# A change to a kernel

A Trainium2 kernel in raw Bass. Each change is traced through the code before it is run; then its result is given, and at the end why.

## The inputs

From the reference program:

~~~python
kernel_name = 'mk_macaron_d1_jaxref_r4_7a5e9a'
_drawn_inputs = setup_inputs
def setup_inputs(seed: int=0):
    np.random.seed(seed)
    _w = jnp.asarray
    def _L0_attn_setup():
        import jax, jax.numpy as jnp
        import numpy as np
        DIM = 256
        NUM_HEADS = 16
        DIM_HEAD = DIM // NUM_HEADS
        def _softmax(logits, axis=-1):
            logits = logits - jnp.max(logits, axis=axis, keepdims=True)
            e = jnp.exp(logits)
            return e / jnp.sum(e, axis=axis, keepdims=True)
        key = jax.random.key(seed)
        kx, kq, kk, kv, ko = jax.random.split(key, 5)
        s = 1.0 / np.sqrt(DIM)
        return {'x': jax.random.normal(kx, (4, 512, DIM), dtype=jnp.float32), 'Wq': jax.random.uniform(kq, (DIM, DIM), jnp.float32, -s, s), 'Wk': jax.random.uniform(kk, (DIM, DIM), jnp.float32, -s, s), 'Wv': jax.random.uniform(kv, (DIM, DIM), jnp.float32, -s, s), 'Wo': jax.random.uniform(ko, (DIM, DIM), jnp.float32, -s, s)}
    _L0_attn_in = _L0_attn_setup()
    def _L0_ffn_setup():
        import jax, jax.numpy as jnp
        import numpy as np
        BLOCK = 16
        _GRID = jnp.array([0.0, 0.5, 1.0, 1.5, 2.0, 3.0, 4.0, 6.0], dtype=jnp.float32)
        _MID = jnp.array([0.25, 0.75, 1.25, 1.75, 2.5, 3.5, 5.0], dtype=jnp.float32)
        def fp4_quant_dequant(x):
            shape = x.shape
            xb = x.reshape(shape[:-1] + (shape[-1] // BLOCK, BLOCK))
            scale = jnp.max(jnp.abs(xb), axis=-1, keepdims=True) / 6.0
            scale = jnp.maximum(scale, jnp.float32(1e-12))
            xn = xb / scale
            idx = jnp.searchsorted(_MID, jnp.abs(xn))
            q = _GRID[idx] * jnp.sign(xn) * scale
            return q.reshape(shape)
        def fp4_linear(x, w):
            xq = fp4_quant_dequant(x)
            wq = fp4_quant_dequant(w)
            return jnp.einsum('bsk,nk->bsn', xq, wq)
        key = jax.random.key(seed)
        k1, k2, k3, k4 = jax.random.split(key, 4)
        H, I = (256, 704)
        x = jax.random.normal(k1, (4, 1024, H), dtype=jnp.float32)
        w_gate = jax.random.normal(k2, (I, H), dtype=jnp.float32) * 0.02
        w_up = jax.random.normal(k3, (I, H), dtype=jnp.float32) * 0.02
        w_down = jax.random.normal(k4, (H, I), dtype=jnp.float32) * 0.02
        return {'x': x, 'w_gate': w_gate, 'w_up': w_up, 'w_down': w_down}
    _L0_ffn_in = _L0_ffn_setup()
    _d = {'L0_attn_x': _L0_attn_in['x'], 'L0_attn_Wq': _L0_attn_in['Wq'], 'L0_attn_Wk': _L0_attn_in['Wk'], 'L0_attn_Wv': _L0_attn_in['Wv'], 'L0_attn_Wo': _L0_attn_in['Wo'], 'L0_ffn_w_gate': _L0_ffn_in['w_gate'], 'L0_ffn_w_up': _L0_ffn_in['w_up'], 'L0_ffn_w_down': _L0_ffn_in['w_down']}
    _x0 = _d['L0_attn_x']
    _d['L0_attn_x'] = jax.random.normal(jax.random.fold_in(jax.random.key(seed), 1), (8, 1024, 256), dtype=_x0.dtype)
    del _x0
    return _d
def setup_inputs(seed=0):
    import zlib
    import numpy as np
    out = dict(_drawn_inputs(seed))
    spreads = {}
    factors = {'L0_attn_Wq': 5.036, 'L0_attn_Wk': 4.892}
    for name, (base, spread) in spreads.items():
        noise = np.random.default_rng([zlib.crc32(name.encode()), seed]).standard_normal(out[name].shape)
        drawn = base * np.exp(spread * noise) if base else spread * noise
        out[name] = jnp.asarray(drawn.astype(out[name].dtype))
    for name, factor in factors.items():
        out[name] = (out[name] * factor).astype(out[name].dtype)
    return out
~~~

## The kernel

This version passes the check below. Parts that the changes do not touch are left out, as marked.

~~~python
import numpy as np
import concourse.bass as bass
from concourse import mybir
from contextlib import ExitStack
F32 = mybir.dt.float32
BF16 = mybir.dt.bfloat16
F32R = mybir.dt.float32r
U32 = mybir.dt.uint32
ALU = mybir.AluOpType
ACT = mybir.ActivationFunctionType
AX = mybir.AxisListType
P = 128
BATCH, SEQ, DIM = 8, 1024, 256
HIDDEN = 704
HEADS, DH = 16, 16
ROWS = BATCH * SEQ
TILES = ROWS // P
SEQ_TILES = SEQ // P
KD = DIM // P
KH = -(-HIDDEN // P)
LAST_H = HIDDEN - (KH - 1) * P
# ... lines 22 to 24 left out
CHUNK = 512
# ... lines 26 to 32 left out
GROUP = 4
GROUPS = HEADS // GROUP
STACK = 6 * DH
STACK_MAX = STACK + 2
VCOLS = DH + 1
VPAD = 32
RING = 4
# ... lines 40 to 48 left out
def build(nc, x_in, wq_in, wk_in, wv_in, wo_in, wg_in, wu_in, wd_in, y_out):
    V, S, G, T = nc.vector, nc.scalar, nc.gpsimd, nc.tensor
    top = ExitStack()
    with top:
        def sem(name):
            return top.enter_context(nc.semaphore(name))
        def sb(ctx, name, shape, dt):
            return ctx.enter_context(nc.sbuf_tensor(name, shape, dt))
        bank = [top.enter_context(nc.psum_tensor(f"bank{i}", [P, CHUNK], F32)) for i in range(4)]
# ... lines 58 to 60 left out
            return [sb(ctx, f"{name}_{part}", shape, F32R) for part in ("hi", "lo")]
        wguT = split_weight(top, "wguT", [P, KD, 2 * HIDDEN])
        wdT = split_weight(top, "wdT", [P, KH, DIM])
        woT = split_weight(top, "woT", [P, KD, DIM])
        ident = sb(top, "ident", [P, P], F32)
        neg_ident = sb(top, "neg_ident", [P, P], F32R)
        ident_bf = sb(top, "ident_bf", [P, P], BF16)
        mask_qk = sb(top, "mask_qk", [P, GROUP, P], BF16)
        mask_kq = sb(top, "mask_kq", [P, P], BF16)
# ... lines 70 to 75 stand in the diff
        v_ones = nc.dram_tensor("v_ones", [TILES, P, HEADS, VCOLS], F32, kind="Internal").ap()
        max_rows = nc.dram_tensor("max_rows", [BATCH * GROUPS, 2, GROUP * SEQ], BF16, kind="Internal").ap()
        attn_rows = nc.dram_tensor("attn_rows", [ROWS, DIM], F32, kind="Internal").ap()
        x_view = x_in.rearrange("b (t p) d -> p (b t) d", p=P)
        y_view = y_out.rearrange("b (t p) d -> p (b t) d", p=P)
        x_loaded = [sem(f"x_loaded{i}") for i in range(BATCH)]
        with ExitStack() as ctx:
            raw = [sb(ctx, "raw_gate", [P, KH, DIM], F32), sb(ctx, "raw_up", [P, KH, DIM], F32),
                   sb(ctx, "raw_down", [P, KD, HIDDEN], F32)]
            raw_qkvo = sb(ctx, "raw_qkvo", [P, 4, KD, DIM], F32)
            WN = KH * DIM
# ... lines 87 to 89 left out
            mm = sb(ctx, "w_magic", [P, WN], F32)
            uu = sb(ctx, "w_u", [P, WN], F32)
            zeroed, consts, negated, w_step, w_rec, w_over, w_fp4, w_ready, w_tp, w_hi, w_rest, w_lo = (
                sem(n) for n in ("w_zeroed", "consts", "negated", "w_step", "w_rec", "w_over", "w_fp4", "w_ready",
                                 "w_tp", "w_hi", "w_rest", "w_lo"))
            w_loaded = [sem(f"w_loaded{i}") for i in range(4)]
# ... lines 96 to 110 left out
            for o in range(KD):
                for n in range(KH):
                    cols = P if n < KH - 1 else LAST_H
# ... lines 114 to 120 left out
                def _(sp):
                    sp.wait_ge(zeroed, 1)
                    for w, src in enumerate((wg_in, wu_in)):
                        full = (KH - 1) * P
                        sp.dma_start(raw[w][:, 0:KH - 1, :],
                                     src[0:full, :].rearrange("(n p) k -> p n k", p=P)).then_inc(w_loaded[w], 16)
                        sp.dma_start(raw[w][0:LAST_H, KH - 1, :], src[full:HIDDEN, :]).then_inc(w_loaded[w], 16)
                    sp.dma_start(raw[2][:, :, :], wd_in.rearrange("(o p) n -> p o n", p=P)).then_inc(w_loaded[2], 16)
                    for w, src in enumerate((wq_in, wk_in, wv_in, wo_in)):
                        sp.dma_start(raw_qkvo[:, w, :, :],
                                     src.rearrange("(o p) k -> p o k", p=P)).then_inc(w_loaded[3], 16)
                    for b in range(BATCH):
                        t = slice(b * SEQ_TILES, (b + 1) * SEQ_TILES)
                        sp.dma_start(xs[:, t, :], x_view[:, t, :]).then_inc(x_loaded[b], 16)
# ... lines 135 to 236 left out
                def _(act):
                    def copy(q, part, ready, copied):
                        act.wait_ge(ready, q + 1)
                        for slot, (_, _, dst, cols, rows) in enumerate(fours[q]):
                            last = S.copy(dst[part], place(q, slot, cols, rows))
                        last.then_inc(copied, 1)
                    for q in range(len(fours)):
                        copy(q, 0, w_tp, w_hi)
                        if q:
                            copy(q - 1, 1, w_rest, w_lo)
                    copy(len(fours) - 1, 1, w_rest, w_lo)
# ... lines 248 to 251 left out
        def feed_forward(phase, store):
# ... lines 253 to 255 left out
            with ExitStack() as ctx:
# ... lines 257 to 298 left out
                with nc.Block() as block:
# ... lines 300 to 458 left out
                    def _(pe):
# ... lines 460 to 467 left out
                        def step(i, par):
# ... lines 469 to 491 left out
                            if ok(i - 2):
                                done(pe, "hT_hi", i - 2)
                                for at, rows, src, dst in HT_PIECES:
                                    last = T.matmul(hT_ps[at][0:rows, src], neg_ident[0:rows, 0:rows],
                                                    hT[0][0:rows, par, dst], start=False, stop=True,
                                                    skip_group_check=True)
# ... lines 498 to 507 left out
                                last.then_inc(s["down"], 1)
                        steps(pe, step)
                    if store:
                        @block.sync
                        def _(sp):
                            with sp.Fori(0, TILES // 2) as it:
                                sp.wait_ge(s["resid"], it * 2 + (base + 2))
# ... lines 515 to 520 stand in the diff
        v_out = [sem(f"qkv_v_out{i}") for i in range(2)]
        def project_qkv():
            s = qkv_sem
            CT = CHUNK // P
            CHUNKS = ROWS // CHUNK
            with ExitStack() as ctx:
                stats = sb(ctx, "qkv_stats", [P, CT, 6], F32)
# ... lines 528 to 531 left out
                zT = [sb(ctx, f"qkv_zT_{part}", [P, 2, KD, CHUNK], F32R) for part in ("hi", "lo")]
# ... lines 533 to 538 left out
                def done(eng, name, c):
                    if isinstance(c, int) and c < 0:
                        return
                    eng.wait_ge(s[name], c + 1)
                def part_done(eng, name, c, j, per):
                    if isinstance(c, int) and c < 0:
                        return
# ... lines 546 to 557 stand in the diff
                    return flat(xs[:, bass.ds(c * CT + t, 1), :])
                with nc.Block() as block:
                    @block.vector
                    def _(dve):
                        def step(c, par, turn):
                            def rests(js):
                                for j in js:
# ... lines 565 to 582 left out
                            if has(c + 1):
                                done(dve, "zT_hi", c + 1)
                                for k in range(KD):
                                    last = V.tensor_tensor(zT[1][:, 1 - par, k, :], zT_ps[:, k, :],
# ... lines 587 to 654 left out
                    def _(act):
                        act.wait_ge(s["ones"], 1)
                        def step(c, par, turn):
                            def highs(js):
                                for j in js:
                                    part_done(act, "qk", c, j, 4)
                                    S.copy(parts[:, par, j, 0, :], qk_ps[j][:, :]).then_inc(s["hi"], 1)
                            if has(c):
                                if not (isinstance(c, int) and c < 2):
                                    act.wait_ge(parts_out[par], turn * 64)
                                    act.wait_ge(v_out[par], turn * 16)
# ... lines 666 to 671 left out
                            if has(c):
                                for j in range(2):
                                    part_done(act, "rest", c, j, 4)
                                    S.copy(parts[:, par, j, 1, :], rest[:, par, j, :]).then_inc(s["mid"], 1)
                                highs((2, 3))
                                for j in range(2, 4):
                                    part_done(act, "rest", c, j, 4)
                                    S.copy(parts[:, par, j, 1, :], rest[:, par, j, :]).then_inc(s["mid"], 1)
# ... lines 680 to 686 left out
                    def _(sp):
                        def step(c, par, turn):
                            if not has(c):
                                return
                            done(sp, "lo", c * 4 + 3)
                            for j in range(4):
                                m = (j % 2) * P
                                sp.dma_start(qk_parts[j // 2][:, m:m + P, bass.ds(c * CHUNK, CHUNK)]
                                             .rearrange("a p c -> p a c"), parts[:, par, j, :, :]
                                             ).then_inc(parts_out[par], 16)
                            done(sp, "v_sb", c * 2 + 1)
# ... lines 698 to 713 stand in the diff
            STEPS = [(0, t) for t in range(4)] + [(1, t) for t in range(8)]
            NS = len(STEPS)
            widths = [CHUNK - max(0, t - 4 * j) * P for j, t in STEPS]
            UNITS = []
# ... lines 718 to 733 stand in the diff
                mT = sb(ctx, "mT", [GROUP * SEQ_TILES, 2, P], BF16)
                o_sb = sb(ctx, "o_sb", [P, CHUNK], F32)
# ... lines 736 to 742 stand in the diff
                    if isinstance(value, int) and value <= 0:
                        return
                    eng.wait_ge(s[name], value)
                def groups(eng, group):
                    for g in range(GROUPS):
                        group(0, g, False)
                    with eng.Fori(1, BATCH - 1) as b:
# ... lines 750 to 753 left out
                LAST = (BATCH - 1, GROUPS - 1)
                def later(b, g, ahead, last):
                    if last and g + ahead >= GROUPS:
                        return None
                    return b + (g + ahead) // GROUPS, (g + ahead) % GROUPS
                def before(b, g):
                    if g:
                        return b, g - 1
                    return None if isinstance(b, int) and b == 0 else (b - 1, GROUPS - 1)
# ... lines 763 to 783 stand in the diff
                            once(sp, "m_lo", n, 1)
                            once(sp, "m_hi", n, 1)
                            slot = max_rows[bass.ds(n, 1), :, :].rearrange("o a c -> (o a) c")
# ... lines 787 to 793 stand in the diff
                            once(sp, "ao", n2, 1)
# ... lines 795 to 815 stand in the diff
                            sp.wait_ge(ao_stored[j], 16 * NG)
                    def loaded(eng, b, g):
# ... lines 818 to 854 stand in the diff
                                              skip_group_check=True)
# ... lines 856 to 862 stand in the diff
                            for name in ("probsA", "probsB"):
                                once(pe, name, n * NS, i + 1)
# ... lines 865 to 932 stand in the diff
                            for i, w in enumerate(widths):
                                for pair, (sc, pr) in enumerate(pairs):
                                    once(act, sc, n * NS, i + 1)
                                    once(act, "pv", n * NS, i - 1)
                                    S.activation(probs[:, pair, i % 2, :, 0:w], scores[pair][:, :, 0:w], ACT.Exp,
                                                 scale=DH ** -0.5).then_inc(s[pr], 1)
                                if i == 0 and prev:
# ... lines 940 to 1011 stand in the diff
        a_loaded = [sem(f"a_loaded{i}") for i in range(A_RING)]
        def project_out():
            s = out_sem
            CT = CHUNK // P
            CHUNKS = ROWS // CHUNK
            with ExitStack() as ctx:
                a = sb(ctx, "out_a", [P, A_RING, CT, DIM], F32)
                aT = [sb(ctx, f"out_aT_{part}", [P, 2, KD, CHUNK], F32R) for part in ("hi", "lo")]
                aT_ps = wide
                proj_ps = (bank[0:2], bank[2:4])
                def done(eng, name, c):
                    if isinstance(c, int) and c < 0:
                        return
                    eng.wait_ge(s[name], c + 1)
                def has(c):
                    return not isinstance(c, int) or 0 <= c < CHUNKS
                def chunks(eng, step):
                    for c in range(-1, A_RING):
                        step(c, c % A_RING, c // A_RING)
                    with eng.Fori(1, CHUNKS // A_RING - 1) as turn:
                        for n in range(A_RING):
                            step(turn * A_RING + n, n, turn)
                    for c in range(CHUNKS - A_RING, CHUNKS):
                        step(c, c % A_RING, c // A_RING)
                with nc.Block() as block:
                    @block.sync
                    def _(sp):
                        def step(c, r, turn):
                            if has(c):
                                done(sp, "aT", c - A_RING)
                                sp.dma_start(a[:, r, :, :], attn_rows[bass.ds(c * CHUNK, CHUNK), :]
                                             .rearrange("(t p) c -> p t c", p=P)).then_inc(a_loaded[r], 16)
                        chunks(sp, step)
                    @block.tensor
                    def _(pe):
                        def step(c, r, turn):
# ... lines 1048 to 1068 left out
                    def _(act):
                        def step(c, r, turn):
                            if has(c + 1):
                                buf = (r + 1) % 2
                                done(act, "proj", c - 1)
                                done(act, "aT", c + 1)
                                for k in range(KD):
                                    last = S.copy(aT[0][:, buf, k, :], aT_ps[buf][:, k, :])
                                last.then_inc(s["aT_hi"], 1)
                        chunks(act, step)
                    @block.vector
                    def _(dve):
                        def step(c, r, turn):
                            if has(c + 1):
                                buf = (r + 1) % 2
                                done(dve, "aT_hi", c + 1)
                                for k in range(KD):
                                    last = V.tensor_tensor(aT[1][:, buf, k, :], aT_ps[buf][:, k, :],
# ... lines 1087 to 1119 left out
~~~

## The check

Each version is built for the chip and then run in the instruction-level simulator with its race detector on. The run must end, and the outputs must be finite and agree with the reference within bounds. A version can fail by a data race, a semaphore race, a deadlock, NaN or inf, wrong values, a read of memory that it has not written, or a refusal by the build. The simulator fills memory that was never written with NaN and refuses most reads of bytes that still belong to an earlier tile.

## Change 1, to the kernel above

~~~diff
--- before.py
+++ after.py
@@ -70,6 +70,10 @@
         relu_bias = sb(top, "relu_bias", [P, 1], F32)
         minus_half = sb(top, "minus_half", [P, 4], F32)
         eps_tile = sb(top, "eps_tile", [P, 4], F32)
+        def group_buffers(ctx, r):
+            return (sb(ctx, f"q_stack{r}", [P, GROUP, SEQ], BF16), sb(ctx, f"k_stack{r}", [P, GROUP, SEQ], BF16),
+                    sb(ctx, f"v_group{r}", [P, SEQ_TILES, GROUP, VCOLS], F32))
+        ring = [group_buffers(top, 0)]
         until_qkv = top.enter_context(ExitStack())
         wqkvT = split_weight(until_qkv, "wqkvT", [P, 3, KD, DIM])
         qk_parts = [nc.dram_tensor(f"{n}_parts", [3, DIM, ROWS], BF16, kind="Internal").ap() for n in "qk"]
@@ -515,6 +519,28 @@
                                 sp.dma_start(y_view[:, bass.ds(it * 2, 2), :],
                                              xs[:, bass.ds(it * 2, 2), :]).then_inc(s["stored"], 16)
                             sp.wait_ge(s["stored"], 16 * (TILES // 2))
+        att_sem = {n: sem(f"att_{n}") for n in
+                   ("cleared smax reduced mx mT m_hi m_lo m_stored scoresA scoresB probsA probsB pv o_sb oT "
+                    "rl ao filled").split()}
+        stack_loaded = [sem(f"stack_loaded{r}") for r in range(RING)]
+        max_loaded = [sem(f"max_loaded{r}") for r in range(RING)]
+        ao_stored = [sem(f"ao_stored{r}") for r in range(2)]
+        LOADS = 6 + 6 + 1
+        def fill(sp, b, g):
+            r = g % RING
+            qs, ks, vs = ring[r]
+            cols = bass.ds(b * SEQ, SEQ)
+            q, k = (p[:, g * GROUP * DH:(g + 1) * GROUP * DH, cols].rearrange("a (h d) t -> a d h t", d=DH)
+                    for p in qk_parts)
+            at = 0
+            for part, times in ((0, 3), (1, 2), (2, 1)):
+                for n in range(times):
+                    sp.dma_start(qs[at:at + DH, :, :], q[part]).then_inc(stack_loaded[r], 16)
+                    sp.dma_start(ks[at:at + DH, :, :], k[n]).then_inc(stack_loaded[r], 16)
+                    at += DH
+            sp.dma_start(vs[:, :, :, :].rearrange("p t h d -> p t (h d)"),
+                         v_ones[bass.ds(b * SEQ_TILES, SEQ_TILES), :, g * GROUP:(g + 1) * GROUP, :]
+                         .rearrange("t p h d -> p t (h d)")).then_inc(stack_loaded[r], 16)
         qkv_sem = {n: sem(f"qkv_{n}") for n in
                    "stats aggr eps rstd z zT zT_hi zT_lo qk hi rest mid lo v v_sb ones".split()}
         parts_out = [sem(f"qkv_parts_out{i}") for i in range(2)]
@@ -546,12 +572,14 @@
                     eng.wait_ge(s[name], c * per + (j + 1))
                 def has(c):
                     return not isinstance(c, int) or 0 <= c < CHUNKS
-                def chunks(eng, step):
+                def chunks(eng, step, before_last=None):
                     for c in range(-2, 2):
                         step(c, c % 2, c // 2)
                     with eng.Fori(0, (CHUNKS - 4) // 2) as it:
                         for par in range(2):
                             step(it * 2 + (2 + par), par, it + 1)
+                    if before_last:
+                        before_last()
                     for c in range(CHUNKS - 2, CHUNKS):
                         step(c, c % 2, c // 2)
                 def tile(c, t):
@@ -698,16 +726,16 @@
                             sp.dma_start(v_ones[bass.ds(c * CT, CT), :, :, :].rearrange("t p h d -> p t (h d)"),
                                          vst[:, par, :, :, :].rearrange("p t h d -> p t (h d)")
                                          ).then_inc(v_out[par], 16)
-                        chunks(sp, step)
+                        def fill_first():
+                            assert SEQ // CHUNK <= CHUNKS - 4
+                            for par in range(2):
+                                sp.wait_ge(v_out[par], 16 * (CHUNKS // 2 - 2))
+                                sp.wait_ge(parts_out[par], 64 * (CHUNKS // 2 - 2))
+                            fill(sp, 0, 0)
+                        chunks(sp, step, fill_first)
                         for par in range(2):
                             sp.wait_ge(v_out[par], 16 * (CHUNKS // 2))
                             sp.wait_ge(parts_out[par], 64 * (CHUNKS // 2))
-        att_sem = {n: sem(f"att_{n}") for n in
-                   ("cleared smax reduced mx mT m_hi m_lo m_stored scoresA scoresB probsA probsB pv o_sb oT "
-                    "rl ao filled").split()}
-        stack_loaded = [sem(f"stack_loaded{r}") for r in range(RING)]
-        max_loaded = [sem(f"max_loaded{r}") for r in range(RING)]
-        ao_stored = [sem(f"ao_stored{r}") for r in range(2)]
         def attention():
             s = att_sem
             NG = BATCH * GROUPS
@@ -718,16 +746,44 @@
             for t in range(SEQ_TILES):
                 for c in range(1 + t // 4):
                     w = min(CHUNK, (t + 1) * P - c * CHUNK)
-                    per = CHUNK // w
+                    per = CHUNK // w if t else 2
                     UNITS += [(h, per, t, c, w) for h in range(0, GROUP, per)]
             NU = len(UNITS)
-            BEFORE = [round(NU * sum(widths[:i]) / sum(widths)) for i in range(NS + 1)]
-            SLOTS = {1: (0, 1, 0, 0, 0), 2: (1, 0, 0, 1, 0), 3: (1, 0, 1, 0, 1), 4: (1, 1, 0, 1, 1), 5: (1, 1, 1, 1, 1)}
-            LOADS = 6 + 6 + 1
+            MAX_STEP = 7
+            turned = list(range(MAX_STEP, NS)) + list(range(MAX_STEP))
+            units_of, seen = {}, 0
+            for i in turned:
+                first = round(NU * seen / sum(widths))
+                seen += widths[i]
+                units_of[i] = [(2 if i >= MAX_STEP else 1, u) for u in range(first, round(NU * seen / sum(widths)))]
+            EARLY = sum(len(units_of[i]) for i in range(MAX_STEP, NS))
+            SLOTS = {0: (0, 0, 0, 0, 0), 1: (0, 1, 0, 0, 0), 2: (1, 0, 0, 1, 0), 3: (1, 0, 1, 0, 1), 4: (1, 1, 0, 1, 1),
+                     5: (1, 1, 1, 1, 1)}
+            TURN_OUT = {1: 1, 5: 0}
+            BANKS = 3
+            ENTRIES, plan = [], {}
+            def enter(what):
+                ENTRIES.append(what)
+                return len(ENTRIES) - 1
+            for i in range(NS):
+                plan[i], left = [], list(units_of[i])
+                for part, count in enumerate(SLOTS[len(left)]):
+                    plan[i].append(("part", part))
+                    for n in range(count):
+                        plan[i].append(("entry", enter(("unit", *left.pop(0)))))
+                    if i == MAX_STEP and part == 2:
+                        plan[i].append(("entry", enter(("turn_max",))))
+                if i in TURN_OUT:
+                    plan[i].append(("entry", enter(("turn_out", TURN_OUT[i]))))
+            NE = len(ENTRIES)
+            assert NE == NU + 3 and NE % BANKS == 0
+            bank_of = {what: e % BANKS for e, what in enumerate(ENTRIES)}
+            FIRST = ([("unit", 0, u) for u in range(NU)] + [("unit", 1, u) for u in range(2)] + [("turn_max", 0)]
+                     + [("unit", 1, u) for u in range(2, EARLY)])
+            first_bank_of = {what: e % BANKS for e, what in enumerate(FIRST)}
             with ExitStack() as ctx:
-                qs = sb(ctx, "q_stack", [P, RING, GROUP, SEQ], BF16)
-                ks = sb(ctx, "k_stack", [P, RING, GROUP, SEQ], BF16)
-                vs = sb(ctx, "v_group", [P, RING, SEQ_TILES, GROUP, VCOLS], F32)
+                for r in range(1, RING):
+                    ring.append(group_buffers(ctx, r))
                 probs = sb(ctx, "probs", [P, 2, 2, 2, CHUNK], F32)
                 part_max = sb(ctx, "part_max", [P, GROUP, SEQ_TILES, 2], F32)
                 row_max = sb(ctx, "row_max", [P, GROUP * SEQ_TILES], F32)
@@ -736,7 +792,8 @@
                 rl = sb(ctx, "rl", [P, 4, GROUP], F32)
                 ao = sb(ctx, "ao", [P, 2, 4, GROUP * DH], F32)
                 scores = wide
-                o_ps, misc_ps, smax_ps = bank[0], bank[1], bank[2:4]
+                o_ps, turn_ps = bank[0], bank[1:1 + BANKS]
+                max_bank = turn_ps[bank_of["turn_max",]]
                 pairs = (("scoresA", "probsA"), ("scoresB", "probsB"))
                 def once(eng, name, n, k):
                     value = n + k
@@ -763,21 +820,6 @@
                 with nc.Block() as block:
                     @block.sync
                     def _(sp):
-                        def fill(b, g):
-                            r = g % RING
-                            cols = bass.ds(b * SEQ, SEQ)
-                            q, k = (p[:, g * GROUP * DH:(g + 1) * GROUP * DH, cols]
-                                    .rearrange("a (h d) t -> a d h t", d=DH) for p in qk_parts)
-                            at = 0
-                            for part, times in ((0, 3), (1, 2), (2, 1)):
-                                for n in range(times):
-                                    sp.dma_start(qs[at:at + DH, r, :, :], q[part]).then_inc(stack_loaded[r], 16)
-                                    sp.dma_start(ks[at:at + DH, r, :, :], k[n]).then_inc(stack_loaded[r], 16)
-                                    at += DH
-                            sp.dma_start(vs[:, r, :, :, :].rearrange("p t h d -> p t (h d)"),
-                                         v_ones[bass.ds(b * SEQ_TILES, SEQ_TILES), :,
-                                                g * GROUP:(g + 1) * GROUP, :].rearrange("t p h d -> p t (h d)")
-                                         ).then_inc(stack_loaded[r], 16)
                         def send_max(b, g):
                             r = g % RING
                             n = b * GROUPS + g
@@ -787,7 +829,7 @@
                             sp.dma_start(slot.rearrange("a (u q) -> u a q", q=P), mT[:, :, :]
                                          ).then_inc(s["m_stored"], 16)
                             sp.wait_ge(s["m_stored"], n * 16 + 16)
-                            sp.dma_start(qs[STACK:STACK_MAX, r, :, :].rearrange("p h t -> p (h t)"), slot
+                            sp.dma_start(ring[r][0][STACK:STACK_MAX, :, :].rearrange("p h t -> p (h t)"), slot
                                          ).then_inc(max_loaded[r], 16)
                         def send_out(b, g, j):
                             n2 = (b * GROUPS + g) * 2 + j
@@ -795,21 +837,21 @@
                             rows = attn_rows[bass.ds(b * SEQ + j * CHUNK, CHUNK), g * GROUP * DH:(g + 1) * GROUP * DH]
                             sp.dma_start(rows.rearrange("(t p) c -> p t c", p=P), ao[:, j, :, :]
                                          ).then_inc(ao_stored[j], 16)
-                        for g in range(3):
-                            fill(0, g)
+                        for g in range(1, 3):
+                            fill(sp, 0, g)
                         send_max(0, 0)
                         def group(b, g, last):
                             n = b * GROUPS + g
                             prev, nxt = before(b, g), later(b, g, 3, last)
                             if nxt:
                                 once(sp, "pv", n * NS, 0)
-                                fill(*nxt)
+                                fill(sp, *nxt)
                             if prev:
                                 send_out(*prev, 1)
+                            send_out(b, g, 0)
                             nxt = later(b, g, 1, last)
                             if nxt:
                                 send_max(*nxt)
-                            send_out(b, g, 0)
                         groups(sp, group)
                         send_out(*LAST, 1)
                         for j in range(2):
@@ -818,37 +860,53 @@
                         eng.wait_ge(stack_loaded[g % RING], b * (16 * LOADS) + 16 * LOADS)
                     @block.tensor
                     def _(pe):
-                        pe.wait_ge(s["filled"], 1)
-                        def max_units(b, g, lo, hi):
-                            r = g % RING
-                            n = b * GROUPS + g
-                            for u in range(lo, hi):
-                                h0, per, t, c, w = UNITS[u]
-                                ps = smax_ps[u % 2][:, 0:per * w].rearrange("p (h w) -> p h w", h=per)
-                                once(pe, "reduced", n * NU, u - 1)
-                                for e in range(per):
-                                    mm = T.matmul(ps[:, e, :], qs[0:STACK, r, h0 + e, t * P:(t + 1) * P],
-                                                  ks[0:STACK, r, h0 + e, c * CHUNK:c * CHUNK + w],
-                                                  start=e == 0, stop=True, skip_group_check=True)
-                                if c == t // 4:
-                                    mm = T.matmul(ps[:, :, w - P:w], ident_bf[:], mask_qk[:, 0:per, :], start=False,
-                                                  stop=True, skip_group_check=True)
-                                mm.then_inc(s["smax"], 1)
-                        def turn_max(b, g):
-                            n = b * GROUPS + g
-                            once(pe, "mx", n, 1)
-                            if not (isinstance(n, int) and n <= 1):
-                                once(pe, "ao", n * 2, -2)
-                            T.transpose(misc_ps[0:GROUP * SEQ_TILES, 0:P], row_max[:], ident[:]).then_inc(s["mT"], 1)
+                        def bank_free(b, g, e):
+                            e -= BANKS
+                            while True:
+                                if e < 0:
+                                    prev = before(b, g)
+                                    if prev is None:
+                                        once(pe, "reduced", 0, NU + EARLY)
+                                        once(pe, "m_lo", 0, 1)
+                                        return
+                                    (b, g), e = prev, e + NE
+                                last = isinstance(b, int) and b == BATCH - 1
+                                kind, *which = ENTRIES[e]
+                                n = b * GROUPS + g
+                                if kind == "unit" and later(b, g, which[0], last):
+                                    once(pe, "reduced", (n + which[0]) * NU, which[1] + 1)
+                                    return
+                                if kind == "turn_max" and later(b, g, 1, last):
+                                    once(pe, "m_lo", n + 1, 1)
+                                    return
+                                if kind == "turn_out" and (which[0] == 0 or before(b, g)):
+                                    once(pe, "ao", n * 2, 1 if which[0] == 0 else 0)
+                                    return
+                                e -= BANKS
+                        def max_unit(b, g, u, ps):
+                            qs, ks, _ = ring[g % RING]
+                            h0, per, t, c, w = UNITS[u]
+                            out = ps[:, 0:per * w].rearrange("p (h w) -> p h w", h=per)
+                            for e in range(per):
+                                mm = T.matmul(out[:, e, :], qs[0:STACK, h0 + e, t * P:(t + 1) * P],
+                                              ks[0:STACK, h0 + e, c * CHUNK:c * CHUNK + w],
+                                              start=e == 0, stop=True, skip_group_check=True)
+                            if c == t // 4:
+                                mm = T.matmul(out[:, :, w - P:w], ident_bf[:], mask_qk[:, 0:per, :], start=False,
+                                              stop=True, skip_group_check=True)
+                            mm.then_inc(s["smax"], 1)
+                        def turn_max(b, g, ps):
+                            once(pe, "mx", b * GROUPS + g, 1)
+                            T.transpose(ps[0:GROUP * SEQ_TILES, 0:P], row_max[:], ident[:]).then_inc(s["mT"], 1)
                         def score_head(b, g, i, pair, e):
-                            r = g % RING
+                            qs, ks, _ = ring[g % RING]
                             n = b * GROUPS + g
                             j, t = STEPS[i]
                             h = 2 * pair + e
                             if e == 0:
                                 once(pe, pairs[pair][1], n * NS, i)
-                            mm = T.matmul(scores[pair][:, e, 0:widths[i]], ks[0:STACK_MAX, r, h, t * P:(t + 1) * P],
-                                          qs[0:STACK_MAX, r, h, (j + 1) * CHUNK - widths[i]:(j + 1) * CHUNK],
+                            mm = T.matmul(scores[pair][:, e, 0:widths[i]], ks[0:STACK_MAX, h, t * P:(t + 1) * P],
+                                          qs[0:STACK_MAX, h, (j + 1) * CHUNK - widths[i]:(j + 1) * CHUNK],
                                           start=True, stop=True)
                             if t >= 4 * j:
                                 mm = T.matmul(scores[pair][:, e, 0:P], ident_bf[:], mask_kq[:], start=False, stop=True,
@@ -856,7 +914,7 @@
                             if e == 1:
                                 mm.then_inc(s[pairs[pair][0]], 1)
                         def values(b, g, i):
-                            r = g % RING
+                            vs = ring[g % RING][2]
                             n = b * GROUPS + g
                             j, t = STEPS[i]
                             w = widths[i]
@@ -865,68 +923,74 @@
                             if t == 0:
                                 once(pe, "o_sb", n * 2, j)
                             for h in range(GROUP):
-                                mm = T.matmul(o_ps[h * VPAD:h * VPAD + VCOLS, CHUNK - w:CHUNK], vs[:, r, t, h, :],
+                                mm = T.matmul(o_ps[h * VPAD:h * VPAD + VCOLS, CHUNK - w:CHUNK], vs[:, t, h, :],
                                               probs[:, h // 2, i % 2, h % 2, 0:w],
                                               start=t == 0, stop=t == 4 * j + 3)
                             mm.then_inc(s["pv"], 1)
-                        def turn_out(b, g, j):
-                            n = b * GROUPS + g
-                            once(pe, "o_sb", n * 2, j + 1)
-                            if isinstance(n, int):
-                                once(pe, "m_lo", 0, min(n + 2, NG))
-                            else:
-                                once(pe, "m_lo", n, 2)
-                            once(pe, "ao", n * 2, j)
+                        def turn_out(b, g, j, ps):
+                            once(pe, "o_sb", (b * GROUPS + g) * 2, j + 1)
                             for t in range(4):
-                                mm = T.transpose(misc_ps[:, t * P:(t + 1) * P], o_sb[:, t * P:(t + 1) * P], ident[:])
+                                mm = T.transpose(ps[:, t * P:(t + 1) * P], o_sb[:, t * P:(t + 1) * P], ident[:])
                             mm.then_inc(s["oT"], 1)
                         loaded(pe, 0, 0)
-                        max_units(0, 0, 0, NU)
-                        turn_max(0, 0)
-                        loaded(pe, 0, 1)
-                        max_units(0, 1, 0, NU)
+                        for e, (kind, g, *which) in enumerate(FIRST):
+                            if e >= BANKS:
+                                kind_before, g_before, *which_before = FIRST[e - BANKS]
+                                if kind_before == "unit":
+                                    once(pe, "reduced", g_before * NU, which_before[0] + 1)
+                                else:
+                                    once(pe, "m_lo", g_before, 1)
+                            if kind == "unit":
+                                if g and which[0] == 0:
+                                    loaded(pe, 0, g)
+                                max_unit(0, g, *which, turn_ps[e % BANKS])
+                            else:
+                                turn_max(0, g, turn_ps[e % BANKS])
+                        pe.wait_ge(s["filled"], RING)
                         def group(b, g, last):
-                            prev, nxt, ahead = before(b, g), later(b, g, 1, last), later(b, g, 2, last)
+                            prev = before(b, g)
                             pe.wait_ge(max_loaded[g % RING], b * 16 + 16)
-                            if ahead:
-                                loaded(pe, *ahead)
                             for i in range(NS):
-                                slots = SLOTS[BEFORE[i + 1] - BEFORE[i]]
-                                u = BEFORE[i]
-                                for part in range(5):
-                                    if part < 4:
-                                        score_head(b, g, i, part // 2, part % 2)
-                                    elif i:
+                                if i == MAX_STEP and later(b, g, 2, last):
+                                    loaded(pe, *later(b, g, 2, last))
+                                for what, at in plan[i]:
+                                    if what == "part" and at < 4:
+                                        score_head(b, g, i, at // 2, at % 2)
+                                    elif what == "part" and i:
                                         values(b, g, i - 1)
-                                    elif prev:
+                                    elif what == "part" and prev:
                                         values(*prev, NS - 1)
-                                    if ahead:
-                                        max_units(*ahead, u, u + slots[part])
-                                        u += slots[part]
-                                if i == 1 and prev:
-                                    turn_out(*prev, 1)
-                                if i == 3 and nxt:
-                                    turn_max(*nxt)
-                                if i == 6:
-                                    turn_out(b, g, 0)
+                                    elif what == "entry":
+                                        kind, *which = ENTRIES[at]
+                                        ps = turn_ps[at % BANKS]
+                                        if kind == "unit" and later(b, g, which[0], last):
+                                            bank_free(b, g, at)
+                                            max_unit(*later(b, g, which[0], last), which[1], ps)
+                                        elif kind == "turn_max" and later(b, g, 1, last):
+                                            bank_free(b, g, at)
+                                            turn_max(*later(b, g, 1, last), ps)
+                                        elif kind == "turn_out" and (which[0] == 0 or prev):
+                                            bank_free(b, g, at)
+                                            turn_out(*((b, g) if which[0] == 0 else prev), which[0], ps)
                         groups(pe, group)
                         values(*LAST, NS - 1)
-                        turn_out(*LAST, 1)
+                        once(pe, "ao", 0, 2 * NG - 1)
+                        turn_out(*LAST, 1, turn_ps[bank_of["turn_out", 1]])
                     @block.scalar
                     def _(act):
                         act.wait_ge(s["cleared"], 2)
-                        def m_hi(b, g):
+                        def m_hi(b, g, ps):
                             n = b * GROUPS + g
                             once(act, "mT", n, 1)
                             if not (isinstance(n, int) and n == 0):
                                 act.wait_ge(s["m_stored"], n * 16)
-                            S.copy(mT[:, 0, :], misc_ps[0:GROUP * SEQ_TILES, 0:P]).then_inc(s["m_hi"], 1)
+                            S.copy(mT[:, 0, :], ps[0:GROUP * SEQ_TILES, 0:P]).then_inc(s["m_hi"], 1)
                         def copy_out(b, g, j):
                             n = b * GROUPS + g
                             once(act, "pv", n * NS, (4, 12)[j])
                             once(act, "oT", n * 2, j)
                             S.copy(o_sb[:], o_ps[:, :]).then_inc(s["o_sb"], 1)
-                        m_hi(0, 0)
+                        m_hi(0, 0, turn_ps[first_bank_of["turn_max", 0]])
                         def group(b, g, last):
                             n = b * GROUPS + g
                             prev, nxt = before(b, g), later(b, g, 1, last)
@@ -940,72 +1004,83 @@
                                     copy_out(*prev, 1)
                                 if i == 4:
                                     copy_out(b, g, 0)
-                                    if nxt:
-                                        m_hi(*nxt)
+                                if i == MAX_STEP and nxt:
+                                    m_hi(*nxt, max_bank)
                         groups(act, group)
                         copy_out(*LAST, 1)
+                    @block.gpsimd
+                    def _(pool):
+                        for r in range(RING):
+                            G.memset(ring[r][1][STACK:STACK_MAX, :, :], -1.0).then_inc(s["filled"], 1)
                     @block.vector
                     def _(dve):
-                        for r in range(RING):
-                            mm = V.memset(ks[STACK:STACK_MAX, r, :, :], -1.0)
                         V.memset(part_max[:], MASKED).then_inc(s["cleared"], 1)
                         V.memset(o_ps[:, :], 0.0).then_inc(s["cleared"], 1)
                         dve.wait_ge(s["cleared"], 2)
-                        V.memset(rl[:], 0.0).then_inc(s["filled"], 1)
-                        def reduce_units(b, g, lo, hi):
+                        def reduce_unit(b, g, u, ps):
                             n = b * GROUPS + g
-                            for u in range(lo, hi):
-                                h0, per, t, c, w = UNITS[u]
-                                if u == 0:
-                                    once(dve, "mx", n, 0)
-                                once(dve, "smax", n * NU, u + 1)
-                                V.tensor_reduce(part_max[:, h0:h0 + per, t, c],
-                                                smax_ps[u % 2][:, 0:per * w].rearrange("p (h w) -> p h w", h=per),
-                                                AX.X, ALU.max).then_inc(s["reduced"], 1)
+                            h0, per, t, c, w = UNITS[u]
+                            if u == 0:
+                                once(dve, "mx", n, 0)
+                            once(dve, "smax", n * NU, u + 1)
+                            V.tensor_reduce(part_max[:, h0:h0 + per, t, c],
+                                            ps[:, 0:per * w].rearrange("p (h w) -> p h w", h=per),
+                                            AX.X, ALU.max).then_inc(s["reduced"], 1)
                         def finish_max(b, g):
                             n = b * GROUPS + g
                             once(dve, "reduced", n * NU, NU)
                             once(dve, "mT", n, 0)
                             V.tensor_reduce(row_max[:], part_max[:, :, :, :].rearrange("p h t c -> p (h t) c"),
                                             AX.X, ALU.max).then_inc(s["mx"], 1)
-                        def m_lo(b, g):
+                        def m_lo(b, g, ps):
                             n = b * GROUPS + g
                             once(dve, "m_hi", n, 1)
-                            V.tensor_tensor(mT[:, 1, :], misc_ps[0:GROUP * SEQ_TILES, 0:P], mT[:, 0, :],
+                            V.tensor_tensor(mT[:, 1, :], ps[0:GROUP * SEQ_TILES, 0:P], mT[:, 0, :],
                                             ALU.subtract).then_inc(s["m_lo"], 1)
+                        def sums(j):
+                            return turn_ps[bank_of["turn_out", j]][:, :].rearrange("p (t h c) -> p t h c", t=4, h=GROUP)
+                        def one_over(b, g, j):
+                            n = b * GROUPS + g
+                            once(dve, "ao", n * 2, j)
+                            once(dve, "oT", n * 2, j + 1)
+                            V.reciprocal(rl[:, :, :], sums(j)[:, :, :, DH:DH + 1].rearrange("p t h o -> p t (h o)")
+                                         ).then_inc(s["rl"], 1)
                         def divide(b, g, j):
                             n = b * GROUPS + g
-                            once(dve, "oT", n * 2, j + 1)
-                            sums = misc_ps[:, :].rearrange("p (t h c) -> p t h c", t=4, h=GROUP)
-                            V.reciprocal(rl[:, :, :], sums[:, :, :, DH:DH + 1].rearrange("p t h o -> p t (h o)")
-                                         ).then_inc(s["rl"], 1)
                             once(dve, "rl", n * 2, j + 1)
                             if not (isinstance(n, int) and n == 0):
                                 dve.wait_ge(ao_stored[j], n * 16)
                             V.tensor_tensor(ao[:, j, :, :].rearrange("p t (h d) -> p t h d", h=GROUP),
-                                            sums[:, :, :, 0:DH],
+                                            sums(j)[:, :, :, 0:DH],
                                             rl[:, :, :].unsqueeze(3).broadcast_to([P, 4, GROUP, DH]),
                                             ALU.mult).then_inc(s["ao"], 1)
-                        reduce_units(0, 0, 0, NU)
-                        finish_max(0, 0)
-                        reduce_units(0, 1, 0, 4)
-                        m_lo(0, 0)
-                        reduce_units(0, 1, 4, NU)
-                        finish_max(0, 1)
+                        for e, (kind, g, *which) in enumerate(FIRST):
+                            if kind == "unit":
+                                reduce_unit(0, g, *which, turn_ps[e % BANKS])
+                            if (kind, g, *which) == ("unit", 0, NU - 1):
+                                finish_max(0, 0)
+                            if (kind, g, *which) == ("unit", 1, 3):
+                                m_lo(0, 0, turn_ps[first_bank_of["turn_max", 0]])
                         def group(b, g, last):
-                            prev, nxt, ahead = before(b, g), later(b, g, 1, last), later(b, g, 2, last)
+                            prev, nxt = before(b, g), later(b, g, 1, last)
                             for i in range(NS):
-                                if ahead:
-                                    reduce_units(*ahead, BEFORE[i], BEFORE[i + 1])
-                                if i == 2 and prev:
-                                    divide(*prev, 1)
-                                if i == 5 and nxt:
-                                    m_lo(*nxt)
-                                if i == 7:
-                                    divide(b, g, 0)
-                            if ahead:
-                                finish_max(*ahead)
+                                units = [(later(b, g, ahead, last), u, turn_ps[bank_of["unit", ahead, u]])
+                                         for ahead, u in units_of[i] if later(b, g, ahead, last)]
+                                halves = {2: (prev, 1), 6: ((b, g), 0)}.get(i)
+                                if i == MAX_STEP and nxt:
+                                    finish_max(*nxt)
+                                if i == MAX_STEP + 1 and nxt:
+                                    m_lo(*nxt, max_bank)
+                                if halves and halves[0]:
+                                    one_over(*halves[0], halves[1])
+                                for of, u, ps in units[:1]:
+                                    reduce_unit(*of, u, ps)
+                                if halves and halves[0]:
+                                    divide(*halves[0], halves[1])
+                                for of, u, ps in units[1:]:
+                                    reduce_unit(*of, u, ps)
                         groups(dve, group)
+                        one_over(*LAST, 1)
                         divide(*LAST, 1)
         out_sem = {n: sem(f"out_{n}") for n in "aT aT_hi aT_lo proj resid".split()}
         A_RING = 4
~~~

### Trace

1. Hunks in order.
 - `ring = [group_buffers(top, 0)]`: stack, key and value buffers of slot 0 move to the outer scope.
 - `att_sem`, `stack_loaded`, `fill` move before the QKV projection. `chunks` gains `before_last`.
 - `fill_first` loads batch 0, group 0 during the projection.
 - t=0 units become 2 heads. `turned`, `plan`, `ENTRIES`, `FIRST` assign units and turns to banks 1 to 3.
 - `ring[1..3]` live in the attention scope.
 - SP swaps `send_out(b, g, 0)` with `send_max`.
 - PE gains `bank_free`. ACT moves `m_hi` to step 7.
 - The ones rows' memset moves to GpSimd and the `rl` memset goes. DVE splits `divide` into `one_over` and `divide`.

2. Early fill. CHUNKS = 8192/512 = 16. Chunks 0 and 1 precede the loop, and the loop issues 2..13, so at `fill_first` each parity has issued 7 chunks. The waits ask for `v_out` 96 and `parts_out` 384, six chunks' worth. The Trainium skill (DMA page) warns that two DMAs in flight on one semaphore can fill a count early. Can chunk 12's increments stand in for chunk 0's? Before writing `parts` for c=12, ACT waits `parts_out[0]` >= 6*64 and `v_out[0]` >= 6*16. SP issues chunk 12 only after `done(sp, "lo", c * 4 + 3)`. The printed lines for `mid` follow ACT's wait, and the low part is what remains after it; the `lo` producer itself is left out. The six earlier chunks have therefore landed before the seventh is issued. Parity 1 with chunk 13 is the same.

3. Bytes read by that fill: columns 0..1023 (chunks 0, 1) and tiles 0..7. Chunks 12 to 15 write elsewhere. The destination `ring[0]` is in the outer scope and nothing else writes it. PE reads it after `loaded(pe, 0, 0)`, 13 DMAs = 208.

4. Space. Attention had 4 slots of 8192+8192+2176 = 18560 bytes and still has 4, so its sum is unchanged. QKV and feed-forward gain 18560.
 - Outer: xs 65536 (if [P, 64, 256] fp32), wguT 22528, wdT 12288, woT 4096, constants about 2600, slot 0 18560, wqkvT 12288 = about 137900.
 - QKV, as indexed: zT 16384, parts 24576, rest 16384, vst 8704, stats 96, giving about 204040.
 - Usable is about 208 KiB, and one z chunk of 4096 still fits. The declarations of z and several others are left out, so the exact total cannot be formed. Feed-forward buffers are also left out. A small residual risk remains.

5. Unit tables. Units by t: 2, 2, 4, 4, 5, 6, 8, 8, so NU = 39. Widths sum to 4608. Steps 7..11 take 4, 5, 3, 2, 1 (EARLY = 15), and steps 0..6 take 5, 3, 2, 1, 4, 5, 4 (39*2304/4608 = 19.5 rounds to 20 in both places). All counts are keys of `SLOTS`. NE = 42 = NU+3, divisible by 3, so both assertions hold. Entries: turn_out 1 is e8 (bank index 2), turn_out 0 is e21 (0), turn_max is e28 (1). A two-head t=0 unit uses 256 columns. Only e == 0 starts, so head 1 overwrites cleared bits and the mask accumulates on both.

6. `FIRST`: 39 units, (1,0), (1,1), turn_max at index 41 (bank index 2), then (1,2..14); 55 entries. Index 44, unit (1,4), waits `m_lo` >= 1. DVE does `m_lo(0, 0, ...)` after unit (1,3), and ACT's `m_hi` needs only `mT`. No cycle. The order does not line up with e0 modulo 3: does group 0 overwrite a live bank? `bank_free` with no previous group waits `reduced` >= 54 and `m_lo` >= 1, which covers all three banks.

7. Middle group n. e8 waits u20 reduced. e11 (step 3) waits e8 through `ao` >= 2n. DVE does this at step 2 by `one_over`, u23, `divide`, and PE issues u23 at e9, before e11. e24 (step 6) waits `ao` >= 2n+1; DVE needs only e21 and e22 first. e28 waits u38 reduced and `mx` >= n+2. `finish_max(*nxt)` opens DVE's step 7 after all 39 units. e31 (step 8) waits `m_lo` >= n+2. DVE reaches it after u0..u3, all issued by e30, and ACT's `m_hi` follows its step 7 exponentials, whose scores PE has issued. No engine waits on a later entry of itself.

8. Could a skipped entry leave a wrong predecessor? Group 0 skips e8; e11 goes back to e5 and waits its reduction. In group 31 e8 finds no units, steps into (7,2) at e41 and back to e23, an ahead-1 unit, and waits it. e21 reaches e24 there. The final turn_out 1 reuses bank index 2, last used by e8 of group 31 (`ao` >= 62), and `once(pe, "ao", 0, 2 * NG - 1)` waits 63, which DVE reaches at step 6.

9. DVE hazards. Unit 0 of group n+2 waits `mx` >= n+2, so `part_max` is free. `row_max` is guarded by `mT`. `one_over` waits `ao` >= 2n+j before rewriting `rl`, and `divide` waits `rl`. `smax` order (units 0..14 ahead 2, then 15..38 ahead 1) agrees on PE and DVE. The reciprocal writes all of [P, 4, 4], so the removed `rl` memset leaves nothing unwritten.

10. Removed ordering: `filled` no longer implies that `o_ps` was cleared. Who orders the DVE memset of `o_ps` before PE's first `values`? ACT begins with `act.wait_ge(s["cleared"], 2)`, and `values` waits `probsA` and `probsB` from ACT. Ordered. The `ks` rows 96..97 are SBUF, legal for GpSimd; four increments meet `filled` >= 4 before any score. Earlier max units read only rows 0..95, and fills write only those rows.

11. `m_hi` for n+1 waits `m_stored` >= 16(n+1), so `mT` is free. `copy_out` waits `oT` before rewriting `o_sb`. turn_out 1 at step 1 needs ACT's step 0 copy; turn_out 0 at step 5 needs its step 4 copy, and PE's values of step 3 were issued in step 4.

12. SP. A fill for n+3 waits `pv` >= 12n, after every score, max unit and value of n-1, whose slot it takes. PE waits `loaded` for n+2 at step 7, and that fill was issued in group n-1 (or initially). `send_out(b, g, 0)` depends on DVE step 6, before the `m_lo` of step 8, so the swap matches production order. `divide` waits `ao_stored[j]` for stores that SP issues a group earlier.

13. Bank collisions: the three turn banks are handed over only by reduction, `m_lo` or `ao`. ACT's read of max_bank precedes `m_lo`, and e31 is the bank's next writer. Bank 0 keeps its `o_sb` guard.

14. Weighing: no ordering fault was found. The riskiest new access is the early fill reading DRAM while chunks 12 and 13 are in flight, closed by ACT's `act.wait_ge(parts_out[par], turn * 64)` ahead of those issues. Space in the partly unseen QKV and feed-forward scopes is the remaining doubt. The forecast is a pass.

Verdict before the run: it passes the check (chance of passing: 86 in 100).

### Result

The version passed the check.

## Why change 1 passed

A near version deadlocked:

~~~text
DeadlockException: Deadlock detected!
simulate(): machine quiescent with 45 timeline(s) still parked — deadlock:
  core 0 I-10893: parked on SemWait { wait: SyncWait { sync_type: semaphore, id: 96, ant_name: Some("barrier_Pool_Activation_PE_DVE_SP_gather"), wait_mode: sem_ge_imm, wait_value: Some(4), wait_reg: None }, receive_overhead_ns: 8 }
  core 0 I-3610: parked on SemWait { wait: SyncWait { sync_type: semaphore, id: 169, ant_name: Some("att_m_lo"), wait_mode: sem_ge_imm, wait_value: Some(2), wait_reg: None }, receive_overhead_ns: 0 }
[cut]
~~~

From that version to this one:

~~~diff
--- before.py
+++ after.py
@@ -1070,4 +1070,6 @@
                                 if i == MAX_STEP and nxt:
                                     finish_max(*nxt)
+                                if i == MAX_STEP + 1 and nxt:
+                                    m_lo(*nxt, max_bank)
                                 if halves and halves[0]:
                                     one_over(*halves[0], halves[1])
@@ -1076,6 +1078,4 @@
                                 if halves and halves[0]:
                                     divide(*halves[0], halves[1])
-                                if i == MAX_STEP + 1 and nxt:
-                                    m_lo(*nxt, max_bank)
                                 for of, u, ps in units[1:]:
                                     reduce_unit(*of, u, ps)
~~~

The tightest place is the hand-over of the `turn_max` bank. `turn_max` is entry 28 and the unit three entries later, entry 31 (unit 4 of the group two ahead), uses the same bank index, 1. `bank_free` makes PE wait `once(pe, "m_lo", n + 1, 1)`, that is `m_lo` >= n+2, before it writes that unit. DVE meets unit 4 as the first unit of its step 8. In the passing version `m_lo(*nxt, max_bank)` stands before `for of, u, ps in units[:1]`, so it needs only units 0 to 3, issued by entry 30, and ACT's `m_hi`.

The near version put `m_lo` after that first `reduce_unit`. DVE then waits for the `smax` of unit 4, PE holds unit 4 until `m_lo`, and `m_lo` stands behind DVE's wait. The strict FIFO of VectorE in the Trainium skill's PSUM page gives no way round. In the first group n = 0, so the wait is `m_lo` >= 2, and the message shows `att_m_lo` with `wait_value: Some(2)`. The message names no engine for that instruction: it may be this PE wait, or SP's `once(sp, "m_lo", n, 1)` in `send_max` for group 1, which asks for the same value. Either one waits for the `m_lo` that DVE never reaches.

The deciding rule comes from the code: a consumer that frees a bank must run before the consumer waits for the bank's next writer.

On a chip. No chip run of this version is shown, and a pass in the simulator leaves that open.

The trace in hindsight. The forecast was right. Step 7 decided it: it put unit 4 at e31 behind `m_lo` >= n+2 and found that DVE reaches `m_lo` after u0..u3, exactly the order that the near version broke. Recounted: 24 units and two output turns fill e0 to e25, so `turn_max` is e28; 55 entries in `FIRST`; `reduced` >= 54. One sentence of step 3 is too wide: it says that nothing else writes `ring[0]`, but the GpSimd memset writes rows 96 and 97 of its key stack, `send_max` writes the same rows of its query stack, and later fills reuse the slot. The forecast does not suffer: the memset and `send_max` touch other rows than the fill, as step 10 says of the memset, and step 12 covers the refills. Step 2 left the `lo` producer unseen, and step 4 could not form the space total because declarations are left out. The pass settles the space doubt for the build, and shows that the simulator's race detector met nothing in the early fill.

To carry over. When PSUM banks rotate through a mixed list of users, find for each non-unit entry the next writer of its bank, and check that the consuming engine frees the bank before it waits for that writer's result.
